# A change to a kernel

A Trainium2 kernel in raw Bass. Each change is traced through the code before it is run; then its result is given, and at the end why.

## The inputs

From the reference program:

~~~python
kernel_name = 'mk_prb_d1_jaxref_r8_3e673c'
~~~

The reference program's inputs, by name, type and shape:

~~~text
L0_attn_x: float32 [8, 512, 128]
L0_attn_ln_g: float32 [128]
L0_attn_ln_b: float32 [128]
L0_attn_combine_w: float32 [128, 256]
L0_attn_combine_b: float32 [128]
L0_attn_f_in_w: float32 [512, 128]
L0_attn_f_conv_w: float32 [256, 4]
L0_attn_f_conv_b: float32 [256]
L0_attn_f_x_w: float32 [40, 256]
L0_attn_f_dt_w: float32 [256, 8]
L0_attn_f_dt_b: float32 [256]
L0_attn_f_A_log: float32 [256, 16]
L0_attn_f_D: float32 [256]
L0_attn_f_out_w: float32 [128, 256]
L0_attn_b_in_w: float32 [512, 128]
L0_attn_b_conv_w: float32 [256, 4]
L0_attn_b_conv_b: float32 [256]
L0_attn_b_x_w: float32 [40, 256]
L0_attn_b_dt_w: float32 [256, 8]
L0_attn_b_dt_b: float32 [256]
L0_attn_b_A_log: float32 [256, 16]
L0_attn_b_D: float32 [256]
L0_attn_b_out_w: float32 [128, 256]
L0_ffn_router_w: float32 [8, 128]
L0_ffn_gate_w: float32 [8, 352, 128]
L0_ffn_up_w: float32 [8, 352, 128]
L0_ffn_down_w: float32 [8, 128, 352]
~~~

## The kernel

This version passes the check below. Parts that the changes do not touch are left out, as marked.

~~~python
import concourse.bass as bass
from concourse import mybir
from contextlib import ExitStack
F32 = mybir.dt.float32
I32 = mybir.dt.int32
U32 = mybir.dt.uint32
ALU = mybir.AluOpType
ACT = mybir.ActivationFunctionType
AX_X = mybir.AxisListType.X
P = 128
NB, L, H = 8, 512, 128
KB = L // P
NBLK = NB * KB
DI, DS, DR, NTAP = 256, 16, 8, 4
NDBC = DR + 2 * DS
G, DD = 4, 32
R = DS // G
J = DI // DD
RH = 2
NSTEP = J * R // RH
UNITS = 2 * NB
E, IF, IFP = 8, 352, 384
NCH = IFP // P
NTILE = NBLK + E - 1
EPS = 1e-5
LAST = UNITS * NSTEP
NP = 3
NA, NH = 3, 10
LEAD = 4
LATE = 2
NW, ND = 2, 2
SILU_SET, EXP_SET = "silu_and_others", "natural_log_exp_and_others"
C_ON_DVE = (LAST - 5, LAST - 3, LAST - 1)
C_ID, C_TRI, C_SEL, C_IOTA, C_THR, C_NOTFIRST, C_TILE = 0, 128, 256, 288, 296, 328, 584
C_SPREAD = C_TILE + NTILE
C_END = C_SPREAD + 4 * P
NCOL = 14
def front_step(v, k):
    return NSTEP * v + k
def fronts(m, k):
    return [v for v in range(1, UNITS) if front_step(v, k) == m]
def turns(m, k):
    return [b for b in range(1, NB) if NSTEP * 2 * b + k == m]
def ln_step(c, part):
    return 3 * c + (-3, 0, 1, 2, 3, 4, 5)[part]
def norms(m, part):
    return [c for c in range(NB) if ln_step(c, part) == m]
R0 = ln_step(NB - 1, 6) + 1
F0 = R0 + 17
G0 = F0 + 15 * NTILE // 4 + 17
def tiles_at(m, k, more=0):
    return [n for n in range(NTILE + more) if F0 + 15 * n // 4 + k == m]
def gather_step(b):
    return G0 + 5 * b - 1 if b >= NB - LATE else max(G0 + 5 * b, NSTEP * (2 * b + 2) + 14)
def gathers(m, k):
    return [b for b in range(NB) if gather_step(b) + k == m]
def out_step(b, k):
    s0 = NSTEP * (2 * b + 1)
    if b < NB - 1:
        return s0 + NSTEP + (11, 11, 12, 12, 11, 13, 14)[k]
    return s0 + (16, 16, 17, NSTEP + 6, 16, NSTEP + 6, NSTEP + 6)[k]
STEPS = max(LAST + 6, out_step(NB - 1, 6) + 1, gather_step(NB - 1) + 9)
def place(s):
    return s // 4, s % 2, (s // 2) % 2
def c_on_pool(m):
    return m + 1 - sum(x <= m for x in C_ON_DVE)
def c_on_dve(m):
    return sum(x <= m for x in C_ON_DVE)
def mamba_moe_kernel(nc, x, in_wT, conv_wT, x_wT, dt_wT, A_log, out_w, comb_wT, comb_b,
                     col_vectors, router_wT, gate_up, down, consts, out):
    ctx = ExitStack()
    with ctx:
        def sb(name, shape, dt=F32):
            return ctx.enter_context(nc.sbuf_tensor(name, shape, dt))
        def sem(name):
            return ctx.enter_context(nc.semaphore(name))
        def sems(name, n):
            return [sem(f"{name}{i}") for i in range(n)]
        def dram(name, shape, dt=F32):
            return nc.dram_tensor(name, shape, dt, kind="Internal").ap()
        xn_d = dram("xn_scratch", (NBLK * P, H))
        base_d = dram("base_scratch", (NBLK * P, H))
        attn_d = dram("attn_scratch", (NBLK * P, H))
        sorted_d = dram("sorted_tokens", (NTILE * P, H))
        ffn_d = dram("sorted_ffn", (NTILE * P, H))
        dbc_d = dram("dbc_scratch", (2, NDBC, L))
        def by_batch(t, b):
            return t.rearrange("(b k p) h -> b p k h", b=NB, p=P)[b]
        cst = sb("cst", [P, C_END])
        ones = sb("ones", [P, P])
        w_in = sb("w_in", [P, 2, NTAP + 1, DI])
        w_x = sb("w_x", [P, 2, 2, NDBC])
        w_dt = sb("w_dt", [DR, 2, DI])
        diag_D = sb("diag_D", [P, P])
        w_out = sb("w_out", [P, 2, 2, H])
        cols = sb("cols", [P, 16])
        A_sb = sb("A_sb", [P, 2, J, R])
        rw = sb("rw", [P, E])
        comb_bias = sb("comb_bias", [1, H])
        xn = sb("xn", [P, KB, H])
        xn2 = sb("xn2", [P, KB, H])
        stats = sb("stats", [P, (NB - 1) * KB, 6])
        moments = sb("moments", [P, NB, KB, 2])
        rstd = sb("rstd", [P, NB, 2, KB])
        shift = sb("shift", [P, NB, 2, KB])
        xnT = sb("xnT", [P, L])
        xpad = sb("xpad", [P, L + 6])
        xi = sb("xi", [P, 2, 2, L])
        tmpA = sb("tmpA", [P, 2, L])
        tmpB = sb("tmpB", [P, 2, L])
        du = sb("du", [P, 3, L])
        zs = sb("zs", [P, 2, 2, L])
        dbc = sb("dbc", [NDBC, L])
        delta_rep = sb("delta_rep", [P, NP, 2, L])
        B_rep = sb("B_rep", [P, 2, R, L])
        C_rep = sb("C_rep", [P, 2, R, L])
        dA = sb("dA", [P, NA, R * L + 1])
        hs = sb("hs", [P, NH, RH * L])
        yg = sb("yg", [P, 2, 2, L])
        base_in = sb("base_in", [P, KB, H])
        gu_w = sb("gu_w", [P, NW, 2, IFP])
        dn_w = sb("dn_w", [P, ND, NCH, H])
        xs = sb("xs", [P, 2, H])
        xsT = sb("xsT", [P, 2, P])
        th_f = sb("th_f", [P, 3, IFP])
        up_f = sb("up_f", [P, 2, IFP])
        ys = sb("ys", [P, 2, H])
        fin = (sb("fin", [P, KB, H]), xn)
        attn_in = sb("attn_in", [P, 2, KB, H])
        xin = attn_in
        logits = sb("logits", [P, NBLK, E])
        pos_u = sb("pos_u", [P, NBLK], U32)
        ej_i = sb("ej_i", [P, NTILE], I32)
        small = sb("small", [P, 64])
        def bank(name):
            return ctx.enter_context(nc.psum_tensor(name, [P, 512], F32))
        Y, F, M = bank("y"), bank("front"), bank("moe")
        in_b = ctx.enter_context(nc.psum_tensor("in_b", [P, R + 1, L], F32))
        ident = cst[:, C_ID:C_ID + P]
        tri = cst[:, C_TRI:C_TRI + P]
        sel = cst[:, C_SEL:C_SEL + DD]
        def spread(j):
            return cst[:, C_SPREAD + j % 4 * P:C_SPREAD + (j % 4 + 1) * P]
        cwb = C_rep[:, 1, :, :].rearrange("p b c -> p (b c)").rearrange("p (d k c) -> p d k c", d=2, k=NTAP)
        inw_t = B_rep[:, 1, :, :].rearrange("p b c -> p (b c)")[:, 0:2 * 2 * DI].rearrange("p (d c) -> p d c", d=2)
        outw_t = hs[:, 0, 0:2 * DI].rearrange("p (d c) -> p d c", d=2)
        combw_t = hs[:, 1, 0:2 * H].rearrange("p (d o) -> p d o", d=2)
        x_rest = hs[:, 2:6, :].rearrange("p a c -> p (a c)")[:, 0:(NB - 1) * KB * H].rearrange(
            "p (n h) -> p n h", h=H)
        def conv_bias(d, h):
            return cols[:, 2 * d + h:2 * d + h + 1]
        def dt_bias(d, h):
            return cols[:, 4 + 2 * d + h:5 + 2 * d + h]
        def scratch(i, n=NBLK * E):
            return gu_w[:, i // 3, :, :].rearrange("p a b -> p (a b)")[:, (i % 3) * 256:(i % 3) * 256 + n]
        in_front, in_back, in_rest, in_all_x = sem("in_front"), sem("in_back"), sem("in_rest"), sem("in_all_x")
        in_x = sems("in_x", 2)
        out_xn = sem("out_xn")
        out_base = sems("out_base", 2)
        in_again = sem("in_again")
        out_dbc = sem("out_dbc")
        in_bc = sems("in_bc", 2)
        in_pair = sems("in_pair", NP)
        in_base, out_attn = sem("in_base"), sem("out_attn")
        out_clear = sem("out_clear")
        in_sort, out_sort = sems("in_sort", 2), sems("out_sort", 2)
        in_xs = sems("in_xs", 2)
        in_expert, in_down = sems("in_expert", NW), sems("in_down", ND)
        out_ys = sems("out_ys", 2)
        in_gather = sems("in_gather", 2)
        in_attn, out_fin = sems("in_attn", 2), sems("out_fin", 2)
        pe_wout, pe_xn_turned, pe_logits, pe_x_turned = sem("pe_wout"), sem("pe_xn_turned"), sem("pe_logits"), sem("pe_x_turned")
        pe_in, pe_z, pe_dbc, pe_dt = sem("pe_in"), sem("pe_z"), sem("pe_dbc"), sem("pe_dt")
        pe_first, pe_du, pe_y, pe_out = sem("pe_first"), sem("pe_du"), sem("pe_y"), sem("pe_out")
        pe_route, pe_xs, pe_gate, pe_up, pe_down = sem("pe_route"), sem("pe_xs"), sem("pe_gate"), sem("pe_up"), sem("pe_down")
        act_xnT, act_logits, act_xpad = sem("act_xnT"), sem("act_logits"), sem("act_xpad")
        act_rstd, act_xn, act_xn2 = sem("act_rstd"), sem("act_xn"), sem("act_xn2")
        act_xin, act_xi, act_z, act_zs = sem("act_xin"), sem("act_xi"), sem("act_z"), sem("act_zs")
        act_dbc, act_dt = sem("act_dbc"), sem("act_dt")
        act_exp, act_log, act_A, act_decay = sem("act_exp"), sem("act_log"), sem("act_A"), sem("act_decay")
        act_first, act_thf, act_xsT, act_ys = sem("act_first"), sem("act_thf"), sem("act_xsT"), sem("act_ys")
        act_y, act_D, act_up, act_out = sem("act_y"), sem("act_D"), sem("act_up"), sem("act_out")
        dve_const, dve_win, dve_diag, dve_wout = sem("dve_const"), sem("dve_win"), sem("dve_diag"), sem("dve_wout")
        dve_norm, dve_shift = sem("dve_norm"), sem("dve_shift")
        dve_delta, dve_du = sem("dve_delta"), sem("dve_du")
        dve_mult, dve_scan, dve_C, dve_gated = sem("dve_mult"), sem("dve_scan"), sem("dve_C"), sem("dve_gated")
        dve_sum, dve_route = sem("dve_sum"), sem("dve_route")
        dve_late = sem("dve_late")
        pool_zero, pool_base, pool_fin = sem("pool_zero"), sem("pool_base"), sem("pool_fin")
        pool_delta, pool_du, pool_C = sem("pool_delta"), sem("pool_du"), sem("pool_C")
        pool_gated, pool_acted, pool_sum = sem("pool_gated"), sem("pool_acted"), sem("pool_sum")
        pool_late = sem("pool_late")
        N_PREFIX = 6
        N_POS, N_TILE_EXPERT = 19, 22
        def wait_delta(e, v, h):
            if v == 0:
                e.wait_ge(dve_delta, h + 1)
            else:
                e.wait_ge(pool_delta, 2 * (v - 1) + h + 1)
        def wait_du(e, v, h):
            if v == 0:
                e.wait_ge(dve_du, h + 1)
            else:
                e.wait_ge(pool_du, 2 * (v - 1) + h + 1)
        def wait_gated(e, i):
            if i < 2 * UNITS - 1:
                e.wait_ge(pool_gated, i + 1)
            else:
                e.wait_ge(dve_gated, 1)
        def wait_sum(e, b):
            if b < NB - 1:
                e.wait_ge(pool_sum, b + 1)
            else:
                e.wait_ge(dve_sum, 1)
        def du_slot(v, h):
            return 1 + v % 2 if h else 0
        def wait_c(e, m):
            e.wait_ge(pool_C, c_on_pool(m))
            if c_on_dve(m):
                e.wait_ge(dve_C, c_on_dve(m))
        def wait_pair(e, q):
            if q == 0:
                e.wait_ge(act_first, 2)
            else:
                e.wait_ge(in_pair[q % NP], 32 * ((q - 1) // NP + 1 if q % NP else q // NP))
        def sync_program(e):
            e.dma_start(xin[:, 0, :, :], by_batch(x, 0)).then_inc(in_x[0], 16)
            n = NTAP * DI
            flat_cwb = cwb.rearrange("p d k c -> p (d k c)")
            e.dma_start(ident, consts[:, C_ID:C_ID + P]).then_inc(in_front, 16)
            e.dma_start(inw_t[:, 0, :], in_wT[:, 0, :]).then_inc(in_front, 16)
            e.dma_start(flat_cwb[:, 0:n], conv_wT[0:n].unsqueeze(0).broadcast_to([P, n])).then_inc(in_front, 16)
            e.dma_start(cols[:, 0:NCOL], col_vectors).then_inc(in_front, 16)
# ... lines 234 to 238 left out
            def store_norm(c):
                e.wait_ge(act_xn, c + 1)
                e.dma_start(by_batch(xn_d, c), xn[:, :, :]).then_inc(out_xn, 16)
            def store_base(c):
                e.wait_ge(pool_base, c + 1)
                e.dma_start(by_batch(base_d, c), xin[:, c % 2, :, :]).then_inc(out_base[c % 2], 16)
            def load_again(b):
                e.wait_ge(pe_x_turned, b)
                e.dma_start(xn2[:, :, :], by_batch(x, b)).then_inc(in_again, 16)
            def store_dbc(v):
                e.wait_ge(act_dbc, v + 1)
                if v >= 2:
                    e.wait_ge(in_bc[v % 2], 32 * (v // 2))
                e.dma_start(dbc_d[v % 2], dbc[:, :]).then_inc(out_dbc, 16)
            def load_bc(v):
                k = v % 2
                e.wait_ge(out_dbc, 16 * (v + 1))
                if v == 1:
                    e.wait_ge(dve_win, 4)
                if v >= 2:
                    e.wait_ge(dve_mult, NSTEP * (v - 1))
                    wait_c(e, NSTEP * (v - 1) - 1)
                for dst, row in ((B_rep, DR), (C_rep, DR + DS)):
                    e.dma_start(dst[:, k, :, :].rearrange("p r t -> p (r t)"),
                                dbc_d[k, row:row + DS, :].rearrange("(g r) t -> g (r t)", g=G)
                                .unsqueeze(0).broadcast_to([DD, G, R * L])).then_inc(in_bc[k], 16)
            def load_pair(v, p):
                q = 4 * v + p
                wait_delta(e, v, p // 2)
                if q >= NP:
                    e.wait_ge(act_decay, 4 * (q - NP) + 4)
                for j in range(2):
                    c = (2 * p + j) % 4 * DD
                    e.dma_start(delta_rep[:, q % NP, j, :], tmpA[c:c + DD, p // 2, :]
                                .unsqueeze(1).broadcast_to([DD, G, L])).then_inc(in_pair[q % NP], 16)
# ... lines 274 to 278 left out
            def clear_sorted(n):
                w = min(KB, NTILE - n)
                if n == 0:
                    e.wait_ge(pool_zero, 1)
                e.dma_start(flat[:, n:n + w, :],
                            up_f[:, :, :].rearrange("p a c -> p (a c)")[:, 0:w * H].rearrange(
                                "p (n h) -> p n h", h=H)).then_inc(out_clear, 16)
# ... lines 286 to 368 left out
        def tensor_program(e):
            def turn_xn(c):
                e.wait_ge(act_xn, c + 1)
                if c == 0:
                    e.wait_ge(act_z, 2)
                else:
                    e.wait_ge(act_logits, c)
                for k in range(KB):
                    i = e.transpose(M[:, k * P:(k + 1) * P], xn[:, k, :], ident)
                i.then_inc(pe_xn_turned, 1)
            def router(c):
                e.wait_ge(act_xnT, c + 1)
                for k in range(KB):
                    i = e.matmul(M[:, k * E:(k + 1) * E], xnT[:, k * P:(k + 1) * P], rw[:, :], start=True, stop=True)
                i.then_inc(pe_logits, 1)
            def turn_x(b):
                e.wait_ge(act_xn2, b + 1)
                if b == 0:
                    e.wait_ge(in_front, 64)
                else:
                    e.wait_ge(act_z, 2 * (2 * b - 1) + 2)
                    if b >= 2:
                        e.wait_ge(act_out, b - 1)
                for k in range(KB):
                    i = e.transpose(F[:, k * P:(k + 1) * P], xn2[:, k, :], ident)
                i.then_inc(pe_x_turned, 1)
# ... lines 395 to 414 left out
            def z_proj(v, h):
                b, d = divmod(v, 2)
                if v == 0:
                    e.wait_ge(act_first, h + 1)
                elif h:
                    e.wait_ge(act_z, 2 * v + 1)
                else:
                    e.wait_ge(act_dt, 2 * v + 2)
                e.matmul((M if v == 0 and h else F)[:, :], w_in[:, d, NTAP, h * P:(h + 1) * P], xpad[:, 3:3 + L],
                         start=True, stop=True).then_inc(pe_z, 1)
            def x_proj(v):
                d = v % 2
                e.wait_ge(act_xi, 2 * v + 2)
                if v == 0:
                    e.wait_ge(in_rest, 112)
                for h in range(2):
                    i = e.matmul(F[0:NDBC, :], w_x[:, d, h, :], xi[:, v % 2, h, :], start=(h == 0), stop=(h == 1))
                i.then_inc(pe_dbc, 1)
            def dt_proj(v, h):
                d = v % 2
                if h and v:
                    e.wait_ge(act_dt, 2 * v + 1)
                else:
                    e.wait_ge(act_dbc, v + 1)
                e.matmul((M if v == 0 and h else F)[:, :], w_dt[:, d, h * P:(h + 1) * P], dbc[0:DR, :], start=True, stop=True).then_inc(pe_dt, 1)
            def spread_du(v, j):
                wait_du(e, v, j // 4)
                if J * v + j >= 2:
                    e.wait_ge(dve_scan, 2 * (J * v + j - 1))
                e.matmul(in_b[:, R * (j % 2), :], spread(j), du[:, du_slot(v, j // 4), :],
                         start=True, stop=True).then_inc(pe_du, 1)
            def first_pair(j):
                e.wait_ge(in_back, 48)
                wait_delta(e, 0, 0)
                e.wait_ge(act_dt, j + 1)
                e.matmul((F, M)[j][:, :], spread(j), tmpA[:, 0, :], start=True, stop=True).then_inc(pe_first, 1)
            def first_skip():
                e.wait_ge(dve_diag, 1)
                e.wait_ge(dve_wout, 1)
                e.matmul(Y[:, :], diag_D[:, :], xi[:, 0, 0, :], start=True, stop=False, skip_group_check=True)
            def sum_states(u, p, rh):
                m = NSTEP * u + 4 * p
                if m and p % 2 == 0 and rh == 0:
                    e.wait_ge(act_D, 2 * u + p // 2)
                wait_c(e, m + 2 + rh)
                for r in range(RH):
                    for w in range(2):
                        c = (2 * p + w) % 4
                        i = e.matmul(Y[c * DD:(c + 1) * DD, :], sel, hs[:, (m + 2 * w + rh) % NH, r * L:(r + 1) * L],
                                     start=False, stop=(rh == 1 and r == RH - 1), skip_group_check=True)
                if rh:
                    i.then_inc(pe_y, 1)
            def bias_mm(b):
                if b < NB - 1:
                    e.wait_ge(act_z, 2 * (2 * b + 3) + 2)
                else:
                    e.wait_ge(act_out, NB - 1)
                if b == 0:
                    e.wait_ge(dve_const, 1)
                e.matmul(F[:, :].rearrange("p (k h) -> p k h", k=KB), ones[0:1, :],
                         comb_bias[:, :].unsqueeze(1).broadcast_to([1, KB, H]),
                         start=True, stop=False, skip_group_check=True)
            def out_mm(b, q):
                wait_gated(e, 4 * b + q)
                for k in range(KB):
                    i = e.matmul(F[:, k * H:(k + 1) * H], yg[:, q // 2, q % 2, k * P:(k + 1) * P],
                                 w_out[:, q // 2, q % 2, :], start=False, stop=(q == 3), skip_group_check=True)
                i.then_inc(pe_out, 1)
# ... lines 483 to 500 left out
            for m in range(STEPS):
                u, s = divmod(m, NSTEP)
                if m % 2 and m + 1 < LAST:
                    v, k = divmod(m + 1, NSTEP)
                    spread_du(v, k // 2)
                for n in tiles_at(m, 10, 2):
# ... lines 507 to 522 left out
                    if n < NTILE:
                        i.then_inc(pe_up, 1)
                if m >= 7 and m - 7 < LAST and (m - 7) % 4 == 0:
                    u2, s2 = divmod(m - 7, NSTEP)
                    sum_states(u2, s2 // 4, 0)
                if m >= 8 and m - 8 < LAST and (m - 8) % 4 == 0:
                    u2, s2 = divmod(m - 8, NSTEP)
                    sum_states(u2, s2 // 4, 1)
# ... lines 531 to 589 left out
        def scalar_program(e):
# ... lines 591 to 597 left out
            def inverse_root(first, n):
                e.wait_ge(dve_norm, 4 * min(first, 1) + 4)
                r = rstd[:, first:first + n, :, :].rearrange("p c i k -> p (c i k)")
                e.activation(r, r, ACT.Ln).then_inc(act_rstd, 1)
                e.wait_ge(act_rstd, 2 * min(first, 1) + 1)
                e.activation(r, r, ACT.Exp, scale=-0.5).then_inc(act_rstd, 1)
            def normalize(dst, src, c, i, done):
                for k in range(KB):
                    o = e.activation(dst[:, k, :], src[:, k, :], ACT.Identity, scale=rstd[:, c, i, k:k + 1],
                                     bias=shift[:, c, i, k:k + 1])
                o.then_inc(done, 1)
            def norm_one(c):
                e.wait_ge(dve_shift, min(c, 1) + 1)
                e.wait_ge(in_x[c % 2], 16 * (c // 2 + 1))
                if c:
                    e.wait_ge(out_xn, 16 * c)
                    e.wait_ge(pe_xn_turned, c)
                    e.wait_ge(pool_base, c)
                normalize(xn, xin[:, c % 2, :, :], c, 0, act_xn)
            def norm_two(b):
                e.wait_ge(dve_shift, min(b, 1) + 1)
                if b == 0:
                    e.wait_ge(in_x[0], 16)
                else:
                    e.wait_ge(in_again, 16 * b)
                normalize(xn2, xn2 if b else xin[:, 0, :, :], b, 1, act_xn2)
            def turned_xn(c):
                e.wait_ge(pe_xn_turned, c + 1)
                e.copy(xnT[:, :], M[:, :]).then_inc(act_xnT, 1)
            def keep_logits(c):
                e.wait_ge(pe_logits, c + 1)
                e.copy(logits[:, c * KB:(c + 1) * KB, :].rearrange("p k e -> p (k e)"),
                       M[:, 0:KB * E]).then_inc(act_logits, 1)
            def turned_x(b):
                e.wait_ge(pe_x_turned, b + 1)
                if b == 0:
                    e.wait_ge(dve_const, 3)
                    e.wait_ge(in_front, 64)
                if b:
                    e.wait_ge(pe_z, 2 * (2 * b - 1) + 2)
                e.activation(xpad[:, 3:3 + L], F[:, :], ACT.Identity,
                             scale=cols[:, 12:13], bias=cols[:, 13:14]).then_inc(act_xpad, 1)
            def first_xi(h):
                e.wait_ge(pe_in, h + 1)
                e.activation(xi[:, 0, h, :], (F, M)[h][:, :], ACT.Silu, bias=conv_bias(0, h)).then_inc(act_xi, 1)
            def keep_xi(v, h):
                e.wait_ge(pe_in, 2 * v + h + 1)
                if v >= 2:
                    e.wait_ge(act_D, 2 * (v - 2) + 1)
                    wait_du(e, v - 2, 1)
                e.activation(xi[:, v % 2, h, :], F[:, :], ACT.Identity, bias=conv_bias(v % 2, h)).then_inc(act_xin, 1)
            def keep_z(v, h):
                e.wait_ge(pe_z, 2 * v + h + 1)
                if v >= 2:
                    wait_gated(e, 2 * (v - 2) + h)
                e.copy(zs[:, v % 2, h, :], (M if v == 0 and h else F)[:, :]).then_inc(act_z, 1)
            def silu(v):
                if v < UNITS:
                    e.wait_ge(act_xin, 2 * v)
                    t = xi[:, v % 2, :, :]
                    e.activation(t, t, ACT.Silu).then_inc(act_xi, 2)
                e.wait_ge(act_z, 2 * (v - 1) + 2)
                t = zs[:, (v - 1) % 2, :, :]
                e.activation(t, t, ACT.Silu).then_inc(act_zs, 2)
            def dbc_out(v):
                e.wait_ge(pe_dbc, v + 1)
                if v >= 1:
                    e.wait_ge(out_dbc, 16 * v)
                    e.wait_ge(pe_dt, 2 * v)
                e.copy(dbc[:, :], F[0:NDBC, :]).then_inc(act_dbc, 1)
            def dt_out(v, h):
                e.wait_ge(pe_dt, 2 * v + h + 1)
                if v >= 1:
                    wait_pair(e, 4 * (v - 1) + 2 * h)
                    wait_pair(e, 4 * (v - 1) + 2 * h + 1)
                t = M if v == 0 and h else F
                e.activation(tmpA[:, h, :], t[:, :], ACT.Relu, bias=dt_bias(v % 2, h))
                e.activation(tmpB[:, h, :], t[:, :], ACT.Abs, bias=dt_bias(v % 2, h)).then_inc(act_dt, 1)
            def softplus(v, h):
                e.wait_ge(act_dt, 2 * v + h + 1)
                e.activation(tmpB[:, h, :], tmpB[:, h, :], ACT.Exp, scale=-1.0).then_inc(act_exp, 1)
                e.wait_ge(act_exp, 2 * v + h + 1)
                e.activation(tmpB[:, h, :], tmpB[:, h, :], ACT.Ln, bias=1.0).then_inc(act_log, 1)
            def next_y(i):
                u, h = divmod(i, 2)
                e.wait_ge(pe_y, 2 * i + 2)
                if u >= 2:
                    e.wait_ge(pe_out, i - 3)
                e.copy(yg[:, u % 2, h, :], Y[:, :]).then_inc(act_y, 1)
                u, h = divmod(i + 1, 2)
                e.wait_ge(act_y, i + 1)
                e.wait_ge(act_xi, i + 2)
                e.activation(Y[:, :], xi[:, u % 2, h, :], ACT.Copy,
                             scale=cols[:, 8 + 2 * (u % 2) + h:9 + 2 * (u % 2) + h]).then_inc(act_D, 1)
# ... lines 692 to 735 left out
            for m in range(STEPS):
# ... lines 737 to 793 left out
                for n in tiles_at(m, 9):
# ... lines 795 to 802 left out
                    if n + 1 < NTILE:
                        if n >= 1:
                            e.wait_ge(pe_up, n)
                        e.copy(xsT[:, (n + 1) % 2, :], M[:, IFP:IFP + P]).then_inc(act_xsT, 1)
                if m + LEAD < LAST:
                    decay(m + LEAD)
                for c in norms(m, 1):
# ... lines 810 to 812 left out
        def vector_program(e):
            def moments_of(first, n, rows, done):
# ... lines 815 to 822 left out
                e.wait_ge(dve_norm, done + 2)
                e.tensor_scalar(rstd[:, first:first + n, 0, :], mom[:, :, :, 1], EPS, None, ALU.add).then_inc(dve_norm, 1)
                e.wait_ge(dve_norm, done + 3)
                e.scalar_tensor_tensor(rstd[:, first:first + n, 1, :], rstd[:, first:first + n, 0, :], EPS,
                                       mom[:, :, :, 1], ALU.mult, ALU.add).then_inc(dve_norm, 1)
            def shifts(first, n):
                e.wait_ge(act_rstd, 2 * min(first, 1) + 2)
                for i in range(2):
                    o = e.scalar_tensor_tensor(shift[:, first:first + n, i, :], rstd[:, first:first + n, i, :], -1.0,
                                               moments[:, first:first + n, :, 0], ALU.mult, ALU.mult)
                o.then_inc(dve_shift, 1)
# ... lines 834 to 846 left out
            def scan(m, first, n):
# ... lines 848 to 859 left out
                if d == 0:
                    e.tensor_tensor_scan(to, a[:, first:first + n], b, 0.0, ALU.mult, ALU.add).then_inc(dve_scan, done)
                else:
                    e.tensor_tensor_scan(to[:, ::-1], a[:, first + 1:first + n + 1][:, ::-1], b[:, ::-1], 0.0,
                                         ALU.mult, ALU.add).then_inc(dve_scan, done)
            def times_C(m):
                u, s = divmod(m, NSTEP)
                p, rh, jj = place(s)
                e.wait_ge(dve_scan, m + 1)
                e.tensor_tensor(hs[:, m % NH, :], hs[:, m % NH, :],
                                C_rep[:, u % 2, RH * rh:RH * rh + RH, :].rearrange("p r t -> p (r t)"),
                                ALU.mult).then_inc(dve_C, 1)
            def last_gate():
                u, h = UNITS - 1, 1
                e.wait_ge(pe_y, 4 * UNITS)
                e.wait_ge(pe_out, 4 * (u // 2))
                e.tensor_tensor(yg[:, u % 2, h, :], Y[:, :], zs[:, u % 2, h, :], ALU.mult).then_inc(dve_gated, 1)
            def last_out():
                e.wait_ge(pe_out, 4 * NB)
                e.wait_ge(dve_late, 1)
                e.tensor_tensor(base_in[:, :, :].rearrange("p k h -> p (k h)"), F[:, :],
                                base_in[:, :, :].rearrange("p k h -> p (k h)"), ALU.add).then_inc(dve_sum, 1)
            def route():
                one, val, pref, cnt, cum, tmp = (scratch(i) for i in range(6))
                ke, ek = "p (k e) -> p k e", "p (e k) -> p e k"
                iota = cst[:, C_IOTA:C_IOTA + E].unsqueeze(1).broadcast_to([P, NBLK, E])
                best, low = small[:, 0:32], small[:, 32:64]
                e.wait_ge(act_logits, NB)
                e.tensor_reduce(best, logits[:, :, :], AX_X, ALU.max).then_inc(dve_route, 1)
                e.wait_ge(dve_route, 1)
                e.tensor_tensor(val.rearrange(ke, e=E), logits[:, :, :],
                                best.unsqueeze(2).broadcast_to([P, NBLK, E]), ALU.is_ge).then_inc(dve_route, 1)
                e.wait_ge(dve_route, 2)
                e.scalar_tensor_tensor(val.rearrange(ke, e=E), val.rearrange(ke, e=E), -float(E), iota,
                                       ALU.mult, ALU.add).then_inc(dve_route, 1)
                e.wait_ge(dve_route, 3)
                e.tensor_reduce(low, val.rearrange(ke, e=E), AX_X, ALU.min).then_inc(dve_route, 1)
                e.wait_ge(dve_route, 4)
                e.tensor_tensor(one.rearrange("p (e k) -> p k e", e=E), val.rearrange(ke, e=E),
                                low.unsqueeze(2).broadcast_to([P, NBLK, E]), ALU.is_equal).then_inc(dve_route, 1)
                e.wait_ge(pe_route, 1)
                e.tensor_copy(cnt, M[:, 256:512]).then_inc(dve_route, 1)
                e.tensor_copy(pref, M[:, 0:256]).then_inc(dve_route, 1)
                e.wait_ge(dve_route, 7)
                e.tensor_tensor_scan(cum, cst[:, C_NOTFIRST:C_NOTFIRST + 256], cnt, 0.0,
                                     ALU.mult, ALU.add).then_inc(dve_route, 1)
                e.wait_ge(dve_route, 8)
                e.tensor_tensor(pref, pref, cum, ALU.add).then_inc(dve_route, 1)
                e.wait_ge(dve_route, 9)
                e.tensor_tensor(pref, pref, cnt, ALU.subtract).then_inc(dve_route, 1)
                e.wait_ge(dve_route, 10)
                total = cum.rearrange(ek, e=E)[:, :, NBLK - 1:NBLK].broadcast_to([P, E, NBLK])
                thr = cst[:, C_THR:C_THR + NBLK].unsqueeze(1).broadcast_to([P, E, NBLK])
                e.tensor_tensor(tmp.rearrange(ek, e=E), total, thr, ALU.is_gt).then_inc(dve_route, 1)
                e.wait_ge(dve_route, 11)
                ntile, end, first = small[:, 0:E], small[:, E:2 * E], small[:, 2 * E:3 * E]
                e.tensor_reduce(ntile, tmp.rearrange(ek, e=E), AX_X, ALU.add).then_inc(dve_route, 1)
                e.wait_ge(dve_route, 12)
                e.tensor_tensor_scan(end, ones[:, 0:E], ntile, 0.0, ALU.mult, ALU.add).then_inc(dve_route, 1)
                e.wait_ge(dve_route, 13)
                e.tensor_tensor(first, end, ntile, ALU.subtract).then_inc(dve_route, 1)
                e.wait_ge(dve_route, 14)
                e.scalar_tensor_tensor(
                    pref.rearrange(ek, e=E), first.unsqueeze(2).broadcast_to([P, E, NBLK]), float(P),
                    pref.rearrange(ek, e=E), ALU.mult, ALU.add).then_inc(dve_route, 1)
                e.wait_ge(dve_route, 15)
                e.tensor_tensor(pref, pref, one, ALU.mult).then_inc(dve_route, 1)
                e.wait_ge(dve_route, 16)
                e.tensor_reduce(low, pref.rearrange("p (e k) -> p k e", e=E), AX_X, ALU.add).then_inc(dve_route, 1)
                e.wait_ge(dve_route, 17)
                e.tensor_copy(pos_u[:, :], low).then_inc(dve_route, 2)
                te = th_f[:, :, :].rearrange("p a c -> p (a c)")[:, 0:NTILE * E]
                e.tensor_tensor(
                    te.rearrange("p (n e) -> p n e", e=E), end.unsqueeze(1).broadcast_to([P, NTILE, E]),
                    cst[:, C_TILE:C_TILE + NTILE].unsqueeze(2).broadcast_to([P, NTILE, E]),
                    ALU.is_le).then_inc(dve_route, 1)
                e.wait_ge(dve_route, 20)
                e.tensor_reduce(tmp[:, 0:NTILE], te.rearrange("p (n e) -> p n e", e=E), AX_X,
                                ALU.add).then_inc(dve_route, 1)
                e.wait_ge(dve_route, 21)
                e.tensor_scalar(ej_i[:, :], tmp[:, 0:NTILE], float(E - 1), None, ALU.min).then_inc(dve_route, 1)
            e.memset(ones[:, :], 1.0).then_inc(dve_const, 1)
            e.memset(xpad[:, 0:NTAP - 1], 0.0).then_inc(dve_const, 1)
            e.memset(xpad[:, L + NTAP - 1:], 0.0).then_inc(dve_const, 1)
            e.memset(dA[:, :, 0:R * L + 1:L], 0.0).then_inc(dve_const, 1)
            e.wait_ge(in_x[0], 16)
            moments_of(0, 1, xin[:, 0, :, :], 0)
            shifts(0, 1)
            def fold_conv(d):
                e.tensor_tensor(w_in[:, d, 0:NTAP, :],
                                inw_t[:, d, 0:DI].unsqueeze(1).broadcast_to([P, NTAP, DI]),
                                cwb[:, d, :, :], ALU.mult).then_inc(dve_win, 1)
                e.tensor_copy(w_in[:, d, NTAP, :], inw_t[:, d, DI:2 * DI]).then_inc(dve_win, 1)
            e.wait_ge(in_front, 64)
            fold_conv(0)
            e.tensor_scalar(diag_D[:, :], ident, cols[:, 8:9], None, ALU.mult).then_inc(dve_diag, 1)
            e.wait_ge(in_back, 48)
            fold_conv(1)
            e.wait_ge(in_all_x, 16)
            moments_of(1, NB - 1, x_rest, 4)
            def delta_du(h):
                e.wait_ge(act_log, h + 1)
                e.tensor_tensor(tmpA[:, h, :], tmpA[:, h, :], tmpB[:, h, :], ALU.add).then_inc(dve_delta, 1)
                e.wait_ge(dve_delta, h + 1)
                e.wait_ge(act_xi, h + 1)
                e.tensor_tensor(du[:, du_slot(0, h), :], tmpA[:, h, :], xi[:, 0, h, :], ALU.mult).then_inc(dve_du, 1)
            delta_du(0)
            e.wait_ge(pe_wout, 1)
            e.tensor_copy(w_out[:, :, :, :].rearrange("p d h o -> p (d h o)"), Y[:, :]).then_inc(dve_wout, 1)
            for m in range(STEPS):
                u, s = divmod(m, NSTEP)
                if m == 2:
                    delta_du(1)
                    shifts(1, NB - 1)
                if m == LAST + 1:
                    b = NB - 1
                    e.wait_ge(in_gather[b % 2], 64 * (b // 2 + 1))
                    e.wait_ge(in_base, 16 * (b + 1))
                    e.tensor_tensor(base_in[:, :, :], base_in[:, :, :], fin[b % 2][:, :, :],
                                    ALU.add).then_inc(dve_late, 1)
                if out_step(NB - 1, 6) == m:
                    last_out()
                if m == R0:
                    route()
                if m == LAST + 5:
                    last_gate()
                if m < LAST and m % 2 == 0:
                    du_B(m)
                elif m < LAST - 1:
                    scan(m - 1, 0, R * L)
                elif m == LAST - 1:
                    for first in (0, RH * L):
                        scan(m - 1, first, RH * L)
                for x in C_ON_DVE:
                    if m % 2 and x in (m - 1, m):
                        times_C(x)
        def gpsimd_program(e):
            def add_base(c):
                e.wait_ge(act_xn, c + 1)
                if c == 0:
                    e.wait_ge(act_xn2, 1)
                e.tensor_tensor(xin[:, c % 2, :, :], xin[:, c % 2, :, :], xn[:, :, :], ALU.add).then_inc(pool_base, 1)
            e.memset(up_f[:, :, :], 0.0).then_inc(pool_zero, 1)
            for m in range(STEPS):
                u, s = divmod(m, NSTEP)
                for c in norms(m, 2):
                    add_base(c)
                for h in range(2):
                    for v in fronts(m, -8 + h):
                        e.wait_ge(act_log, 2 * v + h + 1)
                        e.tensor_tensor(tmpA[:, h, :], tmpA[:, h, :], tmpB[:, h, :], ALU.add).then_inc(pool_delta, 1)
                        e.wait_ge(pool_delta, 2 * (v - 1) + h + 1)
                        e.wait_ge(act_xi, 2 * v + h + 1)
                        if v >= 1 + h:
                            e.wait_ge(pe_du, J * (v - 1 - h) + 4 + 4 * h)
                        e.tensor_tensor(du[:, du_slot(v, h), :], tmpA[:, h, :], xi[:, v % 2, h, :],
                                        ALU.mult).then_inc(pool_du, 1)
                if m % 8 == 6 and 0 <= m // 8 - 1 < 2 * UNITS - 1:
                    i = m // 8 - 1
                    k = (slice(None), i // 2 % 2, i % 2, slice(None))
                    e.wait_ge(act_y, i + 1)
                    e.wait_ge(act_zs, i + 1)
                    e.tensor_tensor(yg[k], yg[k], zs[k], ALU.mult).then_inc(pool_gated, 1)
                for n in tiles_at(m, 12):
                    e.wait_ge(act_up, n + 1)
                    e.wait_ge(act_thf, n + 1)
                    e.tensor_tensor(th_f[:, n % 3, :], th_f[:, n % 3, :], up_f[:, n % 2, :],
                                    ALU.mult).then_inc(pool_acted, 1)
                for b in range(NB - 1):
                    if out_step(b, 6) == m:
                        e.wait_ge(act_out, b + 1)
                        e.wait_ge(in_base, 16 * (b + 1))
                        t = base_in[:, :, :].rearrange("p k h -> p (k h)")
                        if b >= NB - LATE:
                            e.wait_ge(in_gather[b % 2], 64 * (b // 2 + 1))
                            e.tensor_tensor(t, t, fin[b % 2][:, :, :].rearrange("p k h -> p (k h)"),
                                            ALU.add).then_inc(pool_late, 1)
                            e.wait_ge(pool_late, 1)
                        e.tensor_tensor(t, t, xnT[:, :], ALU.add).then_inc(pool_sum, 1)
                for c in range(NB):
                    for k in range(KB):
                        if R0 + 3 + (3 * c + k) // 2 == m:
                            if k == 0:
                                e.wait_ge(in_sort[c % 2], 16 * (c // 2 + 1))
                            if c == 0 and k == 0:
                                e.wait_ge(dve_route, N_POS)
                                e.wait_ge(out_clear, 160)
                            e.indirect_dma_start(
                                out=sorted_d, out_offset=bass.IndirectOffsetOnAxis(
                                    ap=pos_u[:, c * KB + k:c * KB + k + 1], axis=0),
                                in_=attn_in[:, c % 2, k, :], in_offset=None).then_inc(out_sort[c % 2], 16)
                for b in gathers(m, 7):
                    if b < NB - LATE:
                        e.wait_ge(in_attn[b % 2], 16 * (b // 2 + 1))
                        e.wait_ge(in_gather[b % 2], 64 * (b // 2 + 1))
                        e.tensor_tensor(fin[b % 2][:, :, :], fin[b % 2][:, :, :], attn_in[:, b % 2, :, :],
                                        ALU.add).then_inc(pool_fin, 1)
                for b in gathers(m, 0):
                    if b == 0:
                        e.wait_ge(out_ys[0], 16 * (NTILE + 1) // 2)
                        e.wait_ge(out_ys[1], 16 * (NTILE // 2))
                    if b == 1:
                        e.wait_ge(out_xn, 16 * NB)
                        e.wait_ge(pool_base, NB)
                        e.wait_ge(pe_xn_turned, NB)
                    if b in (2, 3, 4, 5, 6, 7):
                        e.wait_ge(out_fin[b % 2], 16 * (b // 2))
                    for k in range(KB):
                        e.indirect_dma_start(
                            out=fin[b % 2][:, k, :], out_offset=None, in_=ffn_d,
                            in_offset=bass.IndirectOffsetOnAxis(
                                ap=pos_u[:, b * KB + k:b * KB + k + 1], axis=0)).then_inc(in_gather[b % 2], 16)
                if m < LAST and m not in C_ON_DVE:
                    p, rh, jj = place(s)
                    e.wait_ge(dve_scan, m + 1)
                    if s == 0:
                        e.wait_ge(in_bc[u % 2], 32 * (u // 2 + 1))
                    e.tensor_tensor(hs[:, m % NH, :], hs[:, m % NH, :],
                                    C_rep[:, u % 2, RH * rh:RH * rh + RH, :].rearrange("p r t -> p (r t)"),
                                    ALU.mult).then_inc(pool_C, 1)
        block = ctx.enter_context(nc.Block())
        block.sync(sync_program)
        block.tensor(tensor_program)
        block.scalar(scalar_program)
        block.vector(vector_program)
        block.gpsimd(gpsimd_program)
def shape_constants():
    import numpy as np
    c = np.zeros((P, C_END), np.float32)
    c[:, C_ID:C_ID + P] = np.eye(P)
    c[:, C_TRI:C_TRI + P] = np.triu(np.ones((P, P)), 1)
    c[:, C_SEL:C_SEL + DD] = np.repeat(np.eye(DD), G, axis=0)
    c[:, C_IOTA:C_IOTA + E] = np.arange(E)
    c[:, C_THR:C_THR + NBLK] = P * np.arange(NBLK)
    c[:, C_NOTFIRST:C_NOTFIRST + E * NBLK] = np.tile(np.arange(NBLK) > 0, E)
    c[:, C_TILE:C_TILE + NTILE] = np.arange(NTILE)
    c[:, C_SPREAD:C_SPREAD + 4 * P] = np.repeat(np.eye(P), G, axis=1)
    return c
def kernel(**inputs):
    import numpy as np
    import concourse.bacc as bacc
    from concourse.bass_utils import run_bass_kernel_spmd
    a = {k: np.asarray(v) for k, v in inputs.items()}
    def both(name, lay):
        return np.ascontiguousarray(np.stack([lay(a[f"L0_attn_{d}_{name}"]) for d in "fb"]))
    def halves(v):
        return v.reshape(2, P).T
    gate_up = np.zeros((E, P, 2, IFP), np.float32)
    gate_up[:, :, 0, :IF] = a["L0_ffn_gate_w"].transpose(0, 2, 1)
    gate_up[:, :, 1, :IF] = a["L0_ffn_up_w"].transpose(0, 2, 1)
    down = np.zeros((E, IFP, H), np.float32)
    down[:, :IF] = a["L0_ffn_down_w"].transpose(0, 2, 1)
    arrays = {
        "x": a["L0_attn_x"].reshape(NBLK * P, H),
        "in_wT": both("in_w", lambda w: w.T).transpose(1, 0, 2),
        "conv_wT": both("conv_w", lambda w: w.T).reshape(2 * NTAP * DI),
        "x_wT": both("x_w", lambda w: w.T.reshape(2, P, NDBC).transpose(1, 0, 2)).transpose(1, 0, 2, 3),
        "dt_wT": both("dt_w", lambda w: w.T).transpose(1, 0, 2),
        "A_log": both("A_log", lambda w: w.reshape(J, DD, G, R).transpose(1, 2, 0, 3).reshape(P, J, R))
        .transpose(1, 0, 2, 3),
        "out_w": both("out_w", lambda w: w).transpose(1, 0, 2),
        "comb_wT": a["L0_attn_combine_w"].T.reshape(2, P, H).transpose(1, 0, 2),
        "comb_b": a["L0_attn_combine_b"].reshape(1, H),
        "col_vectors": np.concatenate(
            [both(n, halves).transpose(1, 0, 2).reshape(P, 4) for n in ("conv_b", "dt_b", "D")]
            + [a["L0_attn_ln_g"].reshape(P, 1), a["L0_attn_ln_b"].reshape(P, 1)], axis=1),
        "router_wT": a["L0_ffn_router_w"].T,
        "gate_up": gate_up.reshape(E, P, 2 * IFP),
        "down": down.reshape(E, NCH, P, H).transpose(0, 2, 1, 3).reshape(E, P, NCH * H),
        "consts": shape_constants(),
    }
    nc = bacc.Bacc("TRN2", target_bir_lowering=False, num_devices=1)
    fed, args = {}, []
    for name, v in arrays.items():
        v = np.ascontiguousarray(v)
        fed["in_" + name] = v
        args.append(nc.dram_tensor("in_" + name, v.shape, mybir.dt.from_np(v.dtype), kind="ExternalInput").ap())
    out = nc.dram_tensor("out_0", (NBLK * P, H), F32, kind="ExternalOutput").ap()
    mamba_moe_kernel(nc, *args, out)
    r = run_bass_kernel_spmd(nc, [fed], core_ids=[0])
    return r.results[0]["out_0"].reshape(NB, L, H)
~~~

## The check

Each version is built for the chip and then run in the instruction-level simulator with its race detector on. The run must end, and the outputs must be finite and agree with the reference within bounds. A version can fail by a data race, a semaphore race, a deadlock, NaN or inf, wrong values, a read of memory that it has not written, or a refusal by the build. The simulator fills memory that was never written with NaN and refuses most reads of bytes that still belong to an earlier tile.

## Change 1, to the kernel above

~~~diff
--- before.py
+++ after.py
@@ -1068,7 +1068,7 @@
                         e.indirect_dma_start(
                             out=fin[b % 2][:, k, :], out_offset=None, in_=ffn_d,
                             in_offset=bass.IndirectOffsetOnAxis(
-                                ap=pos_u[:, b * KB + k:b * KB + k + 1], axis=0)).then_inc(in_gather[b % 2], 16)
+                                ap=pos_u[:, b * KB + k:b * KB + k + 1], axis=0), compute_op=ALU.add).then_inc(in_gather[b % 2], 16)
                 if m < LAST and m not in C_ON_DVE:
                     p, rh, jj = place(s)
                     e.wait_ge(dve_scan, m + 1)
~~~

### Trace

1. The diff has one hunk. The gather `indirect_dma_start` on the GpSimd queue gains `compute_op=ALU.add`. It touches the destination `fin[b % 2][:, k, :]`, [128, 128] F32 in SBUF, the source `ffn_d`, the offsets `pos_u`, and the semaphore `in_gather[b % 2]`. Shapes, indices, the count of increments and all waits stay as they are.

2. What the operand means: the transfer was a plain write of gathered rows. It now reads the destination, adds the gathered row, and writes the sum. The Trainium skill's DMA page gives per-element accumulate to SWDGE, issued from GpSimd, and this issuer is GpSimd. Source and destination are both F32, so no cast is involved. The page names accumulate-add for an indirect scatter; for a gather into SBUF the Trainium skill does not say more. Nothing printed refuses it.

3. When the gathers run: `R0 = 21 + 5 + 1 = 27`, `F0 = 44`, `NTILE = 32 + 8 - 1 = 39`, and `G0 = 44 + 146 + 17 = 207`. So b=0 is at m=207, b=1 at 212, b=2 at 217, b=6 at 236 and b=7 at 241. All are below `STEPS` = 263, so all eight batches issue 4 gathers each. Each `in_gather[i]` receives 64 per batch, as `64 * (b // 2 + 1)` expects. Counts and deadlock are unaffected.

4. Does the added destination read open a race? The four gathers of a batch write distinct `k` slices, so none touches another's bytes. For b=1, `fin[1]` is `xn`. ScalarE wrote it in `normalize`, and `store_norm` waits `act_xn` before each `out_xn`. The gather waits `out_xn >= 16 * NB`, `pool_base >= 8` and `pe_xn_turned >= 8`, so the write of `xn` precedes the new read. For b >= 2 the wait `out_fin[b % 2] >= 16 * (b // 2)` covers the previous store of that slot. At b=2 that is 16, at b=7 it is 48. The store's own line is left out, but its semaphore is named for it. The suspicion of a race closes on these waits.

5. Who writes the bytes that the add now reads? For b=0 the destination is `fin[0]`, the tensor `sb("fin", [P, KB, H])`, with its own allocation and no alias in the printed lines. The printed writers of `fin[0]` are these gathers and the `pool_fin` add at `gathers(m, 7)`, which for b=0 runs at m=214. No printed memset covers `fin`: the GpSimd memset is `up_f`, and the VectorE ones are `ones`, two ends of `xpad`, and columns of `dA`. Parts of the sync program are left out (274 to 278, 286 to 368), so a load there is not visible, but a plain overwriting gather had no need of one.

6. Following b=0: at m=207, after the `out_ys` waits, gather k=0 reads `fin[0][:, 0, :]`, which holds the simulator's NaN fill. NaN plus a finite FFN row is NaN, and the same holds for k=1 to 3. At m=214 `fin[0] + attn_in[0]` is NaN as well, and that buffer goes to the output of batch 0. Every element of the batch is affected on every schedule.

7. Middle trip: b=2 at m=217 adds onto the NaN left by b=0 in `fin[0]`, so batches 2, 4 and 6 carry it on. At b=6 the late add in the `out_step` branch takes `fin[0]` into `base_in`.

8. The odd side: b=1 adds onto `xn` of batch 7, left from the last `normalize`. That is finite but wrong, of order one. At b=3 the gather adds onto batch 1's finished sum, and so on through b=7, where `dve_late` reads `fin[1]`. These would be wrong values on their own, at m=212, after the NaN at m=207.

9. Weighing: the operand looks legal on this queue, and order and counts hold. The certain fault is an accumulation onto a destination with no initial value. It shows first at b=0, where the unwritten `fin[0]` supplies NaN; the stale sums in `fin[1]` come later. Because unwritten bytes are filled with NaN and so propagate through the add, the forecast is NaN on the way to the output. Its cause is a read of never-written memory, the nearest alternative label.

Verdict before the run: it produces NaN or inf (chance of passing: 2 in 100).

### Result

The version read memory that it had not written, or went out of bounds.

~~~text
RuntimeError: Attempt to read data for sbuf tensor fin (id: 45) accessed memory that's uninitialized
~~~

## Trying a fix

Steps 5 and 6 found it: tensor `fin` (id 45) is `fin[0]`, and the b=0 gather with `compute_op=ALU.add` reads it unwritten. Step 8's stale `xn` and old sums need the same cure: zeros before every batch's gathers, after that slot's waits, with completion awaited.

~~~diff
--- before.py
+++ after.py
@@ -191,4 +191,5 @@
         pool_gated, pool_acted, pool_sum = sem("pool_gated"), sem("pool_acted"), sem("pool_sum")
         pool_late = sem("pool_late")
+        pool_fresh = sem("pool_fresh")
         N_PREFIX = 6
         N_POS, N_TILE_EXPERT = 19, 22
@@ -1065,4 +1066,6 @@
                     if b in (2, 3, 4, 5, 6, 7):
                         e.wait_ge(out_fin[b % 2], 16 * (b // 2))
+                    e.memset(fin[b % 2][:, :, :], 0.0).then_inc(pool_fresh, 1)
+                    e.wait_ge(pool_fresh, b + 1)
                     for k in range(KB):
                         e.indirect_dma_start(
~~~

Each batch's four slices are zero before the adds read them, and zero plus a row is that row. The existing waits protect the slot's last readers, `xn` included, and `wait_ge(pool_fresh, b + 1)` orders the memset before the DMAs. The batches run in order, so the counts 1 to 8 match. One semaphore is added and no memory. What remains is whether the accumulating gather itself passes the simulator and the left-out stores wait as their names suggest. Chance of passing: 90 in 100.

The patched version passed the check.

The pass confirms that zeros ahead of each batch's gathers cure the fault; the patched version was not run on a chip. The operand stays, but adding to zero gives what a plain gather gives, and each batch's gathers now wait for a memset. Clearing `fin[0]` beside the `up_f` memset would serve batch 0 alone. That the left-out stores wait as their names suggest is a guess at left-out lines.

## Why change 1 failed

The rule comes from the DMA page of the Trainium skill: an accumulate reads its destination and writes it later. Before the change each gather overwrote its slice, so no initial value was needed. A chip would be harmed too: `fin[1]` would add onto batch 7's `xn` and later onto finished sums, while `fin[0]` would start from whatever the memory held (not run).

The trace in hindsight. The cause was reached, but the forecast outcome was not the reported one. Step 5 decided it: no printed line writes `fin[0]` before the gather at m=207.

Step 9 is false in "the forecast is NaN on the way to the output": the simulator refused the uninitialized read of `fin` itself, so no NaN travelled on. Steps 6 and 7 likewise carry NaN on, to m=214 and then to batches 2, 4 and 6, which this run did not reach, and step 8 speaks of a NaN at m=207 that was never produced.

Step 2 is too narrow where it ties the page to an indirect scatter: that page says of any accumulating DMA, direct or indirect, that it reads its destination and writes it later.

The recounted step numbers (27, 44, 39, 207, 212, 217, 236, 241, 263) hold. Step 5 leaned on left-out sync lines, and the message settles that they had not initialised all that was read. Step 2's doubt about legality is settled for the build and the simulator only: the patched version keeps the operand and passes. Step 8's stale `fin[1]` was not run on its own; the patched version clears that slot before every gather into it.

To carry over. When a DMA that overwrote its destination gains an accumulate operand, look for the line that initialises each destination buffer before the first transfer and, where the old contents are not meant to count, again at each reuse. If the buffer is in SBUF and was never written, expect the simulator to refuse the read rather than to let NaN flow; if it is reused without being cleared, the transfer adds onto the old contents.
